# Reordering the second layer norm's transposes around the last attention unit, hoisting the next batch's norm statistics, and splitting the norm semaphores per norm

A Trainium2 kernel in raw Bass, reviewed for correctness before it was run.

## The reference

~~~python
import numpy as np
import jax
import jax.numpy as jnp
def _softmax(x, axis=-1):
    return jax.nn.softmax(x, axis=axis)
def _gelu(x):
    return jax.nn.gelu(x, approximate=True)
def _silu(x):
    return jax.nn.silu(x)
def _sigmoid(x):
    return jax.nn.sigmoid(x)
def _layernorm(x, axis=-1, eps=1e-05):
    m = jnp.mean(x, axis=axis, keepdims=True)
    v = jnp.var(x, axis=axis, keepdims=True)
    return (x - m) / jnp.sqrt(v + eps)
def _scatter_add(tgt, idx, src, axis=0):
    return tgt.at[idx].add(src)
def _segment_sum(src, seg, n):
    return jax.ops.segment_sum(src, seg, n)
kernel_name = 'mk_adaln_d1_jaxref_r8_32c2e7'
def setup_inputs(seed: int=0):
    np.random.seed(seed)
    _w = jnp.asarray
    def _L0_attn_setup():
        import jax, jax.numpy as jnp
        import numpy as np
        EMBED_DIM = 256
        NUM_HEADS = 16
        HEAD_DIM = EMBED_DIM // NUM_HEADS
        D_K = 128
        SCALE = 1.0 / float(np.sqrt(HEAD_DIM))
        LAYER_DEPTH = 6 / 12
        BATCH, SEQ = (2, 256)
        key = jax.random.key(seed)
        ks = jax.random.split(key, 8)
        return {'hidden_states': jax.random.normal(ks[0], (BATCH, SEQ, EMBED_DIM), jnp.float32), 'c_attn_w': jax.random.normal(ks[1], (EMBED_DIM, 3 * EMBED_DIM), jnp.float32) * 0.02, 'c_attn_b': jax.random.normal(ks[2], (3 * EMBED_DIM,), jnp.float32) * 0.02, 'c_proj_w': jax.random.normal(ks[3], (EMBED_DIM, EMBED_DIM), jnp.float32) * 0.02, 'c_proj_b': jax.random.normal(ks[4], (EMBED_DIM,), jnp.float32) * 0.02, 'cam_gate': jax.random.normal(ks[5], (D_K,), jnp.float32) * 0.1, 'cam_w0': jax.random.normal(ks[6], (1,), jnp.float32), 'cam_w1': jax.random.normal(ks[7], (1,), jnp.float32)}
    _L0_attn_in = _L0_attn_setup()
    def _L0_ffn_setup():
        import jax, jax.numpy as jnp
        import numpy as np
        L, N, E, H, K = (256, 8, 256, 1024, 8)
        key = jax.random.key(seed)
        ks = jax.random.split(key, 6)
        return {'x': jax.random.normal(ks[0], (L, N, E), dtype=jnp.float32), 'proj1': jax.random.normal(ks[1], (H, E), dtype=jnp.float32) * 0.02, 'proj1_bias': jax.random.normal(ks[2], (H,), dtype=jnp.float32) * 0.02, 'proj2': jax.random.normal(ks[3], (E, H), dtype=jnp.float32) * 0.02, 'proj2_bias': jax.random.normal(ks[4], (E,), dtype=jnp.float32) * 0.02, 'gate_w': jax.random.normal(ks[5], (E, K), dtype=jnp.float32)}
    _L0_ffn_in = _L0_ffn_setup()
    _L0_c = _w((lambda *s: np.random.randn(*s).astype(np.float32) * 0.05)(2, 256))
    _L0_wmod = _w((lambda *s: np.random.randn(*s).astype(np.float32) * 0.05)(256, 6 * 256) * 256 ** (-0.5))
    _d = {'L0_attn_hidden_states': _L0_attn_in['hidden_states'], 'L0_attn_c_attn_w': _L0_attn_in['c_attn_w'], 'L0_attn_c_attn_b': _L0_attn_in['c_attn_b'], 'L0_attn_c_proj_w': _L0_attn_in['c_proj_w'], 'L0_attn_c_proj_b': _L0_attn_in['c_proj_b'], 'L0_attn_cam_gate': _L0_attn_in['cam_gate'], 'L0_attn_cam_w0': _L0_attn_in['cam_w0'], 'L0_attn_cam_w1': _L0_attn_in['cam_w1'], 'L0_ffn_proj1': _L0_ffn_in['proj1'], 'L0_ffn_proj1_bias': _L0_ffn_in['proj1_bias'], 'L0_ffn_proj2': _L0_ffn_in['proj2'], 'L0_ffn_proj2_bias': _L0_ffn_in['proj2_bias'], 'L0_ffn_gate_w': _L0_ffn_in['gate_w'], 'L0_c': _L0_c, 'L0_wmod': _L0_wmod}
    _x0 = _d['L0_attn_hidden_states']
    _d['L0_attn_hidden_states'] = jax.random.normal(jax.random.fold_in(jax.random.key(seed), 1), (2, 1024, 256), dtype=_x0.dtype)
    del _x0
    return _d
def reference(L0_attn_hidden_states, L0_attn_c_attn_w, L0_attn_c_attn_b, L0_attn_c_proj_w, L0_attn_c_proj_b, L0_attn_cam_gate, L0_attn_cam_w0, L0_attn_cam_w1, L0_ffn_proj1, L0_ffn_proj1_bias, L0_ffn_proj2, L0_ffn_proj2_bias, L0_ffn_gate_w, L0_c, L0_wmod):
    def _L0_attn_ref(hidden_states, c_attn_w, c_attn_b, c_proj_w, c_proj_b, cam_gate, cam_w0, cam_w1):
        import jax, jax.numpy as jnp
        import numpy as np
        EMBED_DIM = 256
        NUM_HEADS = 16
        HEAD_DIM = EMBED_DIM // NUM_HEADS
        D_K = 128
        SCALE = 1.0 / float(np.sqrt(HEAD_DIM))
        LAYER_DEPTH = 6 / 12
        BATCH, SEQ = (2, 256)
        qkv = hidden_states @ c_attn_w + c_attn_b
        Q, K, V = jnp.split(qkv, 3, axis=2)
        attn_scores = jnp.einsum('bse,bte->bst', Q, K) * SCALE
        Q_cam, K_cam, V_cam = (Q[:, :, :D_K], K[:, :, :D_K], V[:, :, :D_K])
        base_A = jax.lax.stop_gradient(jax.nn.softmax(jnp.einsum('bsd,btd->bst', Q_cam, K_cam) * SCALE, axis=-1))
        layer_weight = jax.nn.sigmoid(cam_w0[0] + cam_w1[0] * LAYER_DEPTH)
        cam_ctx = jnp.einsum('bst,btd->bsd', base_A, V_cam)
        cam_bias = jnp.einsum('bsd,btd->bst', jnp.tanh(cam_ctx * cam_gate), K_cam)
        cam_bias = cam_bias * (SCALE * layer_weight)
        final_attn = jax.nn.softmax(attn_scores + cam_bias, axis=-1)
        context = jnp.einsum('bst,bte->bse', final_attn, V)
        output = context @ c_proj_w + c_proj_b
        return output
    def _L0_ffn_ref(x, proj1, proj1_bias, proj2, proj2_bias, gate_w):
        import jax, jax.numpy as jnp
        import numpy as np
        L, N, E, H, K = (256, 8, 256, 1024, 8)
        dst = jnp.argmax(jnp.einsum('lne,ek->lnk', x, gate_w), axis=-1)
        h = jax.nn.gelu(jnp.einsum('lne,he->lnh', x, proj1) + proj1_bias, approximate=False)
        out = jnp.einsum('lnh,eh->lne', h, proj2) + proj2_bias
        del dst
        return out
    x = L0_attn_hidden_states
    mod = (_silu(L0_c) @ L0_wmod).reshape(L0_c.shape[0], 6, 1, -1)
    sa, ca, ga, sb, cb, gb = (mod[:, 0], mod[:, 1], mod[:, 2], mod[:, 3], mod[:, 4], mod[:, 5])
    ga = (2 * (ga >= 0) - 1) * jnp.maximum(jnp.abs(ga), 0.25)
    gb = (2 * (gb >= 0) - 1) * jnp.maximum(jnp.abs(gb), 0.25)
    h = _layernorm(x, axis=-1) * (1 + ca) + sa
    x = x + ga * _L0_attn_ref(h, L0_attn_c_attn_w, L0_attn_c_attn_b, L0_attn_c_proj_w, L0_attn_c_proj_b, L0_attn_cam_gate, L0_attn_cam_w0, L0_attn_cam_w1)
    h = _layernorm(x, axis=-1) * (1 + cb) + sb
    x = x + gb * _L0_ffn_ref(h, L0_ffn_proj1, L0_ffn_proj1_bias, L0_ffn_proj2, L0_ffn_proj2_bias, L0_ffn_gate_w)
    return x
_drawn_inputs = setup_inputs
def setup_inputs(seed=0):
    import zlib
    import numpy as np
    out = dict(_drawn_inputs(seed))
    spreads = {}
    factors = {'L0_attn_c_attn_w': 8.0,
     'L0_attn_c_attn_b': 8.0,
     'L0_attn_c_proj_w': 8.0,
     'L0_attn_c_proj_b': 21.408,
     'L0_attn_cam_gate': 8.0,
     'L0_ffn_proj1_bias': 57.953,
     'L0_ffn_proj2_bias': 21.4,
     'L0_ffn_proj1': 3.682,
     'L0_ffn_proj2': 3.164}
    for name, (base, spread) in spreads.items():
        noise = np.random.default_rng([zlib.crc32(name.encode()), seed]).standard_normal(out[name].shape)
        drawn = base * np.exp(spread * noise) if base else spread * noise
        out[name] = jnp.asarray(drawn.astype(out[name].dtype))
    for name, factor in factors.items():
        out[name] = (out[name] * factor).astype(out[name].dtype)
    return out
~~~

## The kernel before

This version passed the check below.

Parts that the change does not touch are left out, as marked.

~~~python
import concourse.bass as bass
from concourse import mybir
from contextlib import ExitStack
F32 = mybir.dt.float32
F32R = mybir.dt.float32r
ACT = mybir.ActivationFunctionType
ALU = mybir.AluOpType
AX = mybir.AxisListType
P = 128
B, S, E, H = 2, 1024, 256, 1024
DK = 128
EC, HC = E // P, H // P
T = S // P
HALF = 512
TH = HALF // P
QSCALE = 0.25
EPS = 1e-5
DEPTH = 0.5
NV = DK + E
UNITS = 2 * T
C_CT, C_BQ, C_BK, C_BVC, C_BV, C_GATE, C_B1, C_W0, C_W1 = 0, 4, 6, 8, 9, 11, 12, 20, 21
NCOLS = 22
def adaln_block_kernel(nc, x, cols, wmod, w_attn, wv_t, wp, rows, w1_t, w2_t, out):
# ... lines 24 to 27 left out
    with ctx:
        def sb(name, shape, dt=F32, scope=ctx):
            return scope.enter_context(nc.sbuf_tensor(name, shape, dt))
        def sem(name):
            return ctx.enter_context(nc.semaphore(name))
# ... lines 33 to 41 left out
        gate_bias = sb("gate_bias", [P, 1])
        minus_half = sb("minus_half", [P, TH])
        modc = sb("modc", [P, B, 8])
        gates = sb("gates", [P, B, 2, E])
# ... lines 46 to 49 left out
        w2_hi, w2_lo = (sb(f"w2_{n}", [P, HC, E], F32R) for n in ("hi", "lo"))
        bst = sb("bst", [P, T, 6])
        mv = sb("mv", [P, T, 2])
        ve = sb("ve", [P, T])
        rstd = sb("rstd", [P, T])
        xn = sb("xn", [P, TH, E])
        h32 = sb("h32", [P, 2, HALF])
# ... lines 57 to 59 left out
        v_hi, v_lo = (sb(f"v_{n}", [P, T, NV], F32R) for n in ("hi", "lo"))
        nmax = sb("nmax", [P, UNITS])
        rsum = sb("rsum", [P, UNITS])
        rinv = sb("rinv", [P, UNITS])
        th = sb("th", [P, 2, 2 * P])
        o1 = sb("o1", [P, 2, E])
# ... lines 66 to 84 left out
        s_ps = [ctx.enter_context(nc.psum_tensor(f"s_ps{i}", [P, 2 * HALF], F32)) for i in range(2)]
        t_ps = [ctx.enter_context(nc.psum_tensor(f"t_ps{i}", [P, HALF], F32)) for i in range(2)]
        a_ps = [ctx.enter_context(nc.psum_tensor(f"a_ps{i}", [P, HALF], F32)) for i in range(2)]
        def s_bank(k):
            return s_ps[k // 2][:, (k % 2) * HALF:(k % 2 + 1) * HALF]
        def f(ap):
            return ap.bitcast(F32)
        cols_in, wmod1_in, wmod2_in, wqk_in, wv_in, wvt_in, wp_in, rows_in, w1_in, w2_in = (
            sem(n) for n in ("cols_in", "wmod1_in", "wmod2_in", "wqk_in", "wv_in", "wvt_in", "wp_in", "rows_in",
                             "w1_in", "w2_in"))
        x_in = [sem(f"x_in{i}") for i in range(2 * B)]
        const_ready, ident_ready, bias_ready, lw_ready, exps_ready, plus1_ready, recip_ready, sct_ready, silu_ready, \
            mod1_psum, mod2_psum, mod_copied, mod_ready, gate_psum, gate_copied, gates_spread, gate_abs, gate_sign, gate_floor, \
            wvp_psum, row_psum, row_added, const_other, consts_ready, wqk_hi_ready, wqk_lo_ready, \
            wv_hi_ready, wv_lo_ready, wffn_hi, wffn_lo = (
                sem(n) for n in ("const_ready", "ident_ready", "bias_ready", "lw_ready", "exps_ready", "plus1_ready",
                                 "recip_ready", "sct_ready", "silu_ready", "mod1_psum", "mod2_psum", "mod_copied",
                                 "mod_ready", "gate_psum", "gate_copied", "gates_spread", "gate_abs", "gate_sign", "gate_floor",
                                 "wvp_psum", "row_psum", "row_added", "const_other", "consts_ready",
                                 "wqk_hi_ready", "wqk_lo_ready", "wv_hi_ready", "wv_lo_ready", "wffn_hi", "wffn_lo"))
        per = {}
        def lsem(name, n):
            s = sem(name)
            per[s] = n
            return s
        bst_ready = lsem("bst_ready", 4)
        mv_ready = lsem("mv_ready", 4)
        ve_ready = lsem("ve_ready", 4)
        rstd_ready = lsem("rstd_ready", 4)
        xn_ready = lsem("xn_ready", 4)
        ht_psum = lsem("ht_psum", 8)
        h32_ready = lsem("h32_ready", 8)
        hhi_ready = lsem("hhi_ready", 8)
        hlo_ready = lsem("hlo_ready", 8)
        qk_psum = lsem("qk_psum", 8)
        qk32_ready = lsem("qk32_ready", 8)
        qkhi_ready = lsem("qkhi_ready", 8)
        qklo_ready = lsem("qklo_ready", 8)
        v_psum = lsem("v_psum", T)
        vhi_ready = lsem("vhi_ready", T)
        vlo_ready = lsem("vlo_ready", T)
        s_psum = lsem("s_psum", UNITS)
        nmax_ready = lsem("nmax_ready", UNITS)
        exp_ready = lsem("exp_ready", UNITS)
        rinv_ready = lsem("rinv_ready", UNITS)
        pnorm_ready = lsem("pnorm_ready", T)
        t_psum = lsem("t_psum", 2 * UNITS)
        pthi_ready = lsem("pthi_ready", 2 * UNITS)
        ptlo_ready = lsem("ptlo_ready", 2 * UNITS)
        ctx_psum = lsem("ctx_psum", T // 2)
        tanh_ready = lsem("tanh_ready", T // 2)
        qcam_ready = lsem("qcam_ready", T)
        qphi_ready = lsem("qphi_ready", T // 2)
        qplo_ready = lsem("qplo_ready", T // 2)
# ... lines 139 to 154 left out
        def mm3(o, st_hi, st_lo, mv_hi, mv_lo, first=True, last=True):
            nc.tensor.matmul(o, st_hi, mv_hi, start=first, stop=False)
            nc.tensor.matmul(o, st_hi, mv_lo, start=False, stop=False)
            return nc.tensor.matmul(o, st_lo, mv_hi, start=False, stop=last)
        def fillers(b, s):
            prep = {0: [("gate", 0)], 1: [("mod", 1)], 2: [("row", 0)]} if b == 0 else {}
            work = {0: [("v", 3)], 1: [("v", 4)], 2: [("v", 5)], 3: [("v", 6), ("qk", 4)], 4: [("v", 7), ("qk", 5)],
                    5: [("qk", 6)], 6: [("qk", 7)]}
            late = {5 + 2 * p: [("ctx", p)] for p in range(T // 2)}
            return work.get(s, []) + prep.get(s, []) + late.get(s, [])
        A_JOBS = [(0, "wvp", 0)]
        for b in range(B):
            A_JOBS += [(b, "v", t) for t in range(3)]
            for s in range(UNITS):
                A_JOBS += [(b, *job) for job in fillers(b, s) if job[0] != "mod"]
            A_JOBS += [(b, "pv", i) for i in range(T)] + [(b, "f2", t) for t in range(T)]
        A_READ_OUT = {"v": vlo_ready, "qk": qk32_ready, "ctx": tanh_ready, "pv": o1_ready, "f2": t2_ready,
                      "wvp": wv_lo_ready, "gate": gate_copied, "row": row_added}
        T_JOBS = []
        for b in range(B):
            if b == 0:
                T_JOBS += [(0, "mod", 0)]
            T_JOBS += [(b, "h", r) for r in range(4)]
            if b == 0:
                T_JOBS += [(0, "mod", 1)]
            T_JOBS += [(b, "p", n) for n in range(2 * UNITS)] + [(b, "h", r) for r in range(4, 8)]
        T_READ_OUT = {"h": h32_ready, "p": ptlo_ready, "mod": mod_copied}
        def a_bank(b, kind, k):
            return a_ps[A_JOBS.index((b, kind, k)) % 2]
        def t_bank(b, kind, k):
            return t_ps[T_JOBS.index((b, kind, k)) % 2]
        def read_out(jobs, signals, job):
            n = jobs.index(job)
            if n < 2:
                return None
            b, kind, k = jobs[n - 2]
            s = signals[kind]
            return s, b * per.get(s, 0) + k + 1
        def gelu_of(n):
            return prob[:, (n % 6) // 2, (n % 2) * HALF:(n % 2 + 1) * HALF]
        def own_half(b):
            return slice(b * P // B, (b + 1) * P // B)
        def other_half(b):
            return own_half(B - 1 - b)
        def add_result(eng, e, b, t):
            wait(eng, t2_ready, b, t + 1)
            wait(eng, x2c_ready, b, t + 1)
            xt = x_all[:, b * T + t, :]
            e.tensor_tensor(xt, xt, o1[:, t % 2, :], ALU.add).then_inc(y_ready, 1)
        QK_JOBS = [(0, 0), (2, 0), (2, 1), (0, 1), (1, 0), (3, 0), (1, 1), (3, 1)]
        block = ctx.enter_context(nc.Block())
# ... lines 206 to 223 left out
            load_x(3)
            sp.wait_ge(gate_floor, 2)
            for b in range(B):
                src = gate_own[own_half(b), :].rearrange("p (v n) -> p v n", v=2)
                for half in (own_half(b), other_half(b)):
                    sp.dma_start(gates[half, b, :, :], src).then_inc(gates_spread, 16)
            wait(sp, v_psum, 0, T)
            wait(sp, qk_psum, 0, 8)
            sp.dma_start(w1_raw[:, :, :], w1_t.rearrange("(c p) n -> p c n", p=P)).then_inc(w1_in, 16)
            sp.dma_start(w2_raw[:, :, :], w2_t.rearrange("(c p) n -> p c n", p=P)).then_inc(w2_in, 16)
            for b in range(B):
                for t in range(T):
                    wait(sp, y_ready, b, t + 1)
                    sp.dma_start(out_v[:, b * T + t, :], x_all[:, b * T + t, :]).then_inc(y_out, 16)
            sp.wait_ge(y_out, 16 * B * T)
        @block.gpsimd
        def _(pool):
            G = nc.gpsimd
            G.memset(ident[:, :], 0.0).then_inc(const_ready, 1)
            G.memset(minus_half[:, :], -0.5).then_inc(const_ready, 1)
            pool.wait_ge(const_ready, 2)
            G.affine_select(out=ident[:, :], in_=ident[:, :], compare_op=ALU.not_equal, fill=1.0,
                            base=0, pattern=[[-1, P]], channel_multiplier=1).then_inc(ident_ready, 1)
            def inv_std(b, n):
                h = slice((n % 2) * TH, (n % 2 + 1) * TH)
                wait(pool, ve_ready, b, n + 1)
                G.tensor_tensor(rstd[:, h], ve[:, h], minus_half[:, :], ALU.pow).then_inc(rstd_ready, 1)
            def divide_by_sum(b, u):
                wait(pool, rinv_ready, b, u + 1)
                G.tensor_scalar(prob[:, u % 3, :], prob[:, u % 3, :], rinv[:, u:u + 1], 1.0,
                                ALU.mult, ALU.mult).then_inc(pnorm_ready, 1)
            def split_ffn(n):
                src, hi, lo, arrived = (w1_raw, w1_hi, w1_lo, w1_in) if n < 4 else (w2_raw, w2_hi, w2_lo, w2_in)
                src, hi, lo = (a[:, :, :].rearrange("p c n -> p (c n)")[:, (n % 4) * HALF:(n % 4 + 1) * HALF]
                               for a in (src, hi, lo))
                pool.wait_ge(arrived, 16)
                G.tensor_scalar(hi, src, 1.0, 1.0, ALU.mult, ALU.mult).then_inc(wffn_hi, 1)
                pool.wait_ge(wffn_hi, n + 1)
                G.tensor_tensor(lo, src, f(hi), ALU.subtract).then_inc(wffn_lo, 1)
            def attn_const(b, t):
                pool.wait_ge(consts_ready, 1)
                wait(pool, xn_ready, b, 1 + t // TH)
                xt = x_all[:, b * T + t, :]
                G.tensor_tensor(xt, xt, consts[:, b, 0, :], ALU.add).then_inc(xc_ready, 1)
            def attn_residual(b, t):
                wait(pool, o1_ready, b, t + 1)
                wait(pool, xc_ready, b, t + 1)
                xt = x_all[:, b * T + t, :]
                G.tensor_tensor(xt, xt, o1[:, t % 2, :], ALU.add).then_inc(x2_ready, 1)
            def ffn_const(b, t):
                wait(pool, xn_ready, b, 3 + t // TH)
                xt = x_all[:, b * T + t, :]
                G.tensor_tensor(xt, xt, consts[:, b, 1, :], ALU.add).then_inc(x2c_ready, 1)
            def floor_gates():
                pool.wait_ge(gate_copied, 1)
                G.tensor_scalar(gate_sgn, gate_own, 0.0, -0.5, ALU.is_ge, ALU.add).then_inc(gate_sign, 1)
                pool.wait_ge(gate_sign, 1)
                G.tensor_tensor(gate_own, gate_own, gate_sgn, ALU.mult).then_inc(gate_abs, 1)
                pool.wait_ge(gate_abs, 1)
                G.tensor_scalar(gate_own, gate_own, 4.0, 0.5, ALU.mult, ALU.max).then_inc(gate_floor, 1)
                pool.wait_ge(gate_floor, 1)
                G.tensor_tensor(gate_own, gate_own, gate_sgn, ALU.mult).then_inc(gate_floor, 1)
            def finish_consts():
                pool.wait_ge(row_added, 1)
                pool.wait_ge(gates_spread, 16 * 2 * B)
                G.tensor_tensor(consts[:, 1, :, :], consts[:, 0, :, :], gates[:, 1, :, :], ALU.mult).then_inc(const_other, 1)
                pool.wait_ge(const_other, 1)
                G.tensor_tensor(consts[:, 0, :, :], consts[:, 0, :, :], gates[:, 0, :, :], ALU.mult).then_inc(consts_ready, 1)
            inv_std(0, 0)
            pool.wait_ge(wqk_hi_ready, 1)
            G.tensor_tensor(wqk_lo[:, :, :], wattn_raw[:, :, 0:2 * E], f(wqk_hi[:, :, :]), ALU.subtract)\
                .then_inc(wqk_lo_ready, 1)
            inv_std(0, 1)
            for b in range(B):
                for s in range(UNITS):
                    if s < T:
                        divide_by_sum(b, s)
                    if b == 0 and s == 1:
                        floor_gates()
                    if b == 0 and s == 4:
                        finish_consts()
                    if b == 0 and s >= T:
                        split_ffn(s - T)
                    if s >= 10:
                        attn_const(b, s - 10)
                    if s >= 11:
                        attn_residual(b, s - 11)
                attn_const(b, 6)
                inv_std(b, 2)
                attn_residual(b, 5)
                attn_const(b, 7)
                attn_residual(b, 6)
                attn_residual(b, 7)
                for t in range(TH):
                    ffn_const(b, t)
                inv_std(b, 3)
                for t in range(TH):
                    if b + 1 < B and t in (1, 2):
                        inv_std(b + 1, t - 1)
                    add_result(pool, G, b, t)
                for t in range(TH, T):
                    ffn_const(b, t)
                for t in range(TH, T if b + 1 < B else T - 1):
                    add_result(pool, G, b, t)
        @block.scalar
        def _(act):
            A = nc.scalar.activation
            act.wait_ge(cols_in, 16)
            A(exps[:, 0:EC * B], cols_sb[:, C_CT:C_CT + EC * B], ACT.Exp, scale=-1.0).then_inc(exps_ready, 1)
            act.wait_ge(lw_ready, 1)
            A(exps[:, EC * B:EC * B + 1], lw_arg[:, :], ACT.Exp, scale=-1.0).then_inc(exps_ready, 1)
            act.wait_ge(wqk_in, 16)
            A(wqk_hi[:, :, :], wattn_raw[:, :, 0:2 * E], ACT.Copy).then_inc(wqk_hi_ready, 1)
            def affine(b, r):
                wait(act, ht_psum, b, r + 1)
                if r >= 2 or b:
                    act.wait_ge(hlo_ready, b * 8 + r - 1)
                act.wait_ge(mod_ready, 1 + r // 4)
                v = 4 * (r // 4) + r % 2
                A(h32[:, r % 2, :], t_bank(b, "h", r)[:, :], ACT.Identity,
                  scale=modc[:, b, v + 2:v + 3], bias=modc[:, b, v:v + 1]).then_inc(h32_ready, 1)
            def qk_bias(b, j):
                m, h = QK_JOBS[j]
                wait(act, qk_psum, b, j + 1)
# ... lines 348 to 358 left out
            def prob_high(b, u):
                for g in range(2):
                    wait(act, t_psum, b, 2 * u + g + 1)
                    if b == 0 and u == 0:
                        act.wait_ge(wv_lo_ready, 1)
                    A(pt_hi[:, (u // 2) % 2, 4 * g:4 * g + 4, (u % 2) * P:(u % 2 + 1) * P],
                      t_bank(b, "p", 2 * u + g)[:, :].rearrange("p (t n) -> p t n", n=P),
                      ACT.Copy).then_inc(pthi_ready, 1)
            def softmax_exp(b, u):
                wait(act, nmax_ready, b, u + 1)
                if b and u < 3:
                    wait(act, glo_ready, b - 1, 2 * HC)
                if u >= 3:
# ... lines 372 to 382 left out
                A(gate_own[:, :], a_bank(0, "gate", 0)[:, :], ACT.Copy).then_inc(gate_copied, 1)
            def gelu(b, n):
                wait(act, f1_psum, b, n + 1)
                if n >= 6:
                    wait(act, glo_ready, b, n - 5)
                A(gelu_of(n), s_bank(n % 4), ACT.Gelu,
                  bias=cols_sb[:, C_B1 + n % HC:C_B1 + n % HC + 1]).then_inc(gelu_ready, 1)
                wait(act, gelu_ready, b, n + 1)
                A(gt_hi[:, n % HC, :], gelu_of(n), ACT.Copy).then_inc(ghi_ready, 1)
            affine(0, 0)
            affine(0, 1)
            for b in range(B):
                if b == 0:
                    act.wait_ge(wv_in, 16)
                    A(wv_hi[:, :, 0:DK], wattn_raw[:, :, 2 * E:2 * E + DK], ACT.Copy)
                    act.wait_ge(wvp_psum, 1)
                    A(wv_hi[:, :, DK:NV], a_bank(0, "wvp", 0)[:, :].rearrange("p (c n) -> p c n", c=EC), ACT.Copy)\
                        .then_inc(wv_hi_ready, 1)
                    affine(0, 2)
                    affine(0, 3)
                for j in range(0 if b == 0 else 1, 4):
                    qk_bias(b, j)
                    if j >= 1:
                        v_high(b, j - 1)
                for s in range(UNITS + 2):
                    if s >= 2:
                        prob_high(b, s - 2)
                    if s < 2:
                        v_high(b, 3 + s)
                    if s < UNITS:
                        softmax_exp(b, s)
                        for kind, k in fillers(b, s):
                            if kind == "v" and s >= 2:
                                v_high(b, k)
                            if kind == "qk":
                                qk_bias(b, k)
                            if kind == "ctx":
                                cam_tanh(b, k)
                            if kind == "gate":
                                copy_gates()
                affine(b, 4)
                affine(b, 5)
                for n in range(HC):
                    gelu(b, n)
                affine(b, 6)
                affine(b, 7)
                if b + 1 < B:
                    affine(b + 1, 0)
                    affine(b + 1, 1)
                for n in range(HC, 2 * HC):
                    gelu(b, n)
                if b + 1 < B:
                    affine(b + 1, 2)
                    affine(b + 1, 3)
                    qk_bias(b + 1, 0)
                    A(lw_scr[:, :], lw_arg[:, :], ACT.Exp)
        @block.vector
        def _(dve):
            V = nc.vector
            dve.wait_ge(cols_in, 16)
            V.tensor_scalar(lw_arg[:, :], cols_sb[:, C_W1:C_W1 + 1], DEPTH, cols_sb[:, C_W0:C_W0 + 1],
                            ALU.mult, ALU.add).then_inc(lw_ready, 1)
            V.tensor_scalar(bq_scaled[:, :], cols_sb[:, C_BQ:C_BQ + 2], QSCALE, None, ALU.mult)
            V.tensor_tensor(gate_bias[:, :], cols_sb[:, C_BVC:C_BVC + 1], cols_sb[:, C_GATE:C_GATE + 1], ALU.mult)
            V.tensor_copy(bvb[:, :, :], cols_sb[:, C_BV:C_BV + 2].rearrange("p (c a) -> p c a", a=1)
                          .to_broadcast([P, EC, P])).then_inc(bias_ready, 1)
            dve.wait_ge(exps_ready, 2)
            V.tensor_scalar(exps[:, :], exps[:, :], 1.0, None, ALU.add).then_inc(plus1_ready, 1)
            dve.wait_ge(plus1_ready, 1)
            V.reciprocal(exps[:, :], exps[:, :]).then_inc(recip_ready, 1)
            dve.wait_ge(recip_ready, 1)
            V.tensor_tensor(sct[:, :, :], cols_sb[:, C_CT:C_CT + EC * B].rearrange("p (c b) -> p c b", b=B),
                            exps[:, 0:EC * B].rearrange("p (c b) -> p c b", b=B), ALU.mult).then_inc(sct_ready, 1)
            V.tensor_scalar(lw_scaled[:, :], exps[:, EC * B:EC * B + 1], QSCALE, None, ALU.mult)
            dve.wait_ge(sct_ready, 1)
            V.tensor_copy(scb[:, :, :, :].rearrange("p c b n -> p (c b) n"),
                          sct[:, :, :].rearrange("p c b -> p (c b)").rearrange("p (m a) -> p m a", a=1)
                          .to_broadcast([P, EC * B, P // B])).then_inc(silu_ready, 1)
            def norm_stats(b, n):
                h = n % 2
                if n < 2:
                    dve.wait_ge(x_in[2 * b + h], 16)
                for t in range(h * TH, (h + 1) * TH):
                    if n >= 2:
                        wait(dve, x2_ready, b, t + 1)
                    last = V.bn_stats(bst[:, t, :], x_all[:, b * T + t, :])
                last.then_inc(bst_ready, 1)
                wait(dve, bst_ready, b, n + 1)
                for t in range(h * TH, (h + 1) * TH):
                    last = V.bn_aggr(mv[:, t, :], bst[:, t, :])
                last.then_inc(mv_ready, 1)
                wait(dve, mv_ready, b, n + 1)
                V.tensor_scalar(ve[:, h * TH:(h + 1) * TH], mv[:, h * TH:(h + 1) * TH, 1], EPS, None, ALU.add)\
                    .then_inc(ve_ready, 1)
            def norm_apply(b, n):
                h = n % 2
                wait(dve, rstd_ready, b, n + 1)
                if n or b:
                    dve.wait_ge(ht_psum, b * 8 + 2 * n)
                for t in range(TH):
                    j = h * TH + t
                    last = V.tensor_scalar(xn[:, t, :], x_all[:, b * T + j, :], mv[:, j, 0:1], rstd[:, j:j + 1],
                                           ALU.subtract, ALU.mult)
                last.then_inc(xn_ready, 1)
            def h_split(b, r):
                h, c = (r // 2) % 2, r % 2
                wait(dve, h32_ready, b, r + 1)
                if b == 0 and r == 4:
                    dve.wait_ge(wffn_lo, 8)
                dst = (slice(None), c, slice(h * HALF, (h + 1) * HALF))
                V.tensor_copy(ht_hi[dst], h32[:, r % 2, :]).then_inc(hhi_ready, 1)
                wait(dve, hhi_ready, b, r + 1)
                V.tensor_tensor(ht_lo[dst], h32[:, r % 2, :], f(ht_hi[dst]), ALU.subtract).then_inc(hlo_ready, 1)
            def qk_split(b, j):
                m, h = QK_JOBS[j]
                hi, lo = (q_hi, q_lo) if m < 2 else (k_hi, k_lo)
                dst = (slice(None), m % 2, slice(h * HALF, (h + 1) * HALF))
                wait(dve, qk32_ready, b, j + 1)
                V.tensor_copy(hi[dst], f32s[:, j % 3, :]).then_inc(qkhi_ready, 1)
                wait(dve, qkhi_ready, b, j + 1)
                V.tensor_tensor(lo[dst], f32s[:, j % 3, :], f(hi[dst]), ALU.subtract).then_inc(qklo_ready, 1)
            def v_low(b, t):
# ... lines 505 to 530 left out
            def attn_gated(b, i):
# ... lines 532 to 538 left out
                V.scalar_tensor_tensor(o1[:, i % 2, :], a_bank(b, "pv", i)[:, 0:E], rinv[:, T + i:T + i + 1],
                                       gates[:, b, 0, :], ALU.mult, ALU.mult).then_inc(o1_ready, 1)
            def ffn_gated(b, i):
                wait(dve, f2_psum, b, i + 1)
                if i >= 2:
# ... lines 544 to 552 left out
            def mod_columns(n):
# ... lines 554 to 558 left out
                V.tensor_scalar(c, c, 1.0, None, ALU.add).then_inc(mod_ready, 1)
            norm_stats(0, 0)
            norm_apply(0, 0)
            mod_columns(0)
            norm_stats(0, 1)
            h_split(0, 0)
            h_split(0, 1)
            norm_apply(0, 1)
            for b in range(B):
                if b == 0:
                    dve.wait_ge(wv_hi_ready, 1)
                    V.tensor_tensor(wv_lo[:, :, 0:DK], wattn_raw[:, :, 2 * E:2 * E + DK], f(wv_hi[:, :, 0:DK]), ALU.subtract)
                    V.tensor_tensor(wv_lo[:, :, DK:NV], a_bank(0, "wvp", 0)[:, :].rearrange("p (c n) -> p c n", c=EC),
                                    f(wv_hi[:, :, DK:NV]), ALU.subtract).then_inc(wv_lo_ready, 1)
                    h_split(0, 2)
                    h_split(0, 3)
                for j in range(0 if b == 0 else 1, 4):
                    qk_split(b, j)
                    if j >= 1:
                        v_low(b, j - 1)
                for s in range(UNITS + 2):
                    if s < UNITS:
                        row_max(b, s)
                    if s < 2:
                        v_low(b, 3 + s)
                    if s >= 2:
                        prob_low(b, s - 2)
                    if s < UNITS:
                        row_recip(b, s)
                    if s == UNITS:
                        norm_apply(b, 2)
                    if s >= T + 3:
                        attn_gated(b, s - T - 3)
                    if s < UNITS:
                        for kind, k in fillers(b, s):
                            if kind == "v" and s >= 2:
                                v_low(b, k)
                            if kind == "qk":
                                qk_split(b, k)
                            if kind == "ctx":
                                q_update(b, k)
                            if kind == "mod":
                                mod_columns(k)
                            if kind == "row":
                                dve.wait_ge(rows_in, 16)
                                dve.wait_ge(row_psum, 1)
                                V.tensor_tensor(consts[:, 0, 0, :], a_bank(0, "row", 0)[:, 0:E], consts[:, 0, 0, :],
                                                ALU.add).then_inc(row_added, 1)
                    if s == UNITS - 1:
                        norm_stats(b, 2)
                h_split(b, 4)
                h_split(b, 5)
                attn_gated(b, T - 1)
                for n in range(HC):
                    gelu_low(b, n)
                    if n == 0:
                        norm_stats(b, 3)
                    if n == 3:
                        norm_apply(b, 3)
                h_split(b, 6)
                h_split(b, 7)
                ffn_gated(b, 0)
                if b + 1 < B:
                    norm_stats(b + 1, 0)
                ffn_gated(b, 1)
                if b + 1 < B:
                    norm_stats(b + 1, 1)
                    norm_apply(b + 1, 0)
                for t in range(2, TH):
                    ffn_gated(b, t)
                if b + 1 < B:
                    h_split(b + 1, 0)
                    h_split(b + 1, 1)
                for n in range(HC, 2 * HC):
                    gelu_low(b, n)
                    if b + 1 < B and n == HC:
                        norm_apply(b + 1, 1)
                if b + 1 < B:
                    h_split(b + 1, 2)
                    h_split(b + 1, 3)
                    qk_split(b + 1, 0)
                for t in range(TH, T):
                    ffn_gated(b, t)
            wait(dve, y_ready, B - 1, T - 1)
            add_result(dve, V, B - 1, T - 1)
        @block.tensor
        def _(pe):
            M = nc.tensor.matmul
            def a_free(b, kind, k):
                if (w := read_out(A_JOBS, A_READ_OUT, (b, kind, k))) is not None:
                    pe.wait_ge(*w)
            def t_free(b, kind, k):
                if (w := read_out(T_JOBS, T_READ_OUT, (b, kind, k))) is not None:
                    pe.wait_ge(*w)
            def modulation(n):
# ... lines 654 to 681 left out
            def bias_row():
# ... lines 683 to 686 left out
                last.then_inc(row_psum, 1)
            def h_transpose(b, r):
                wait(pe, xn_ready, b, r // 2 + 1)
                t_free(b, "h", r)
# ... lines 691 to 718 left out
            def scores(b, u):
# ... lines 720 to 728 left out
                if u == T:
                    wait(pe, qklo_ready, b, 8)
                if u >= T and u % 2 == 0:
                    wait(pe, qplo_ready, b, (u - T) // 2 + 1)
                chunks = 1 if u < T else EC
# ... lines 734 to 766 left out
            def ffn_up(b, n):
# ... lines 768 to 770 left out
                if n < 4:
                    wait(pe, exp_ready, b, UNITS - 1 + n // 2)
                else:
                    wait(pe, gelu_ready, b, n - 3)
# ... lines 775 to 782 left out
                n = slice((i % TH) * P, (i % TH + 1) * P)
                for c in range(c0, c1):
                    if i % TH == 0:
                        wait(pe, glo_ready, b, (i // TH) * HC + c + 1)
                    last = mm3(a_bank(b, "f2", i)[:, 0:E], gt_hi[:, c, n], gt_lo[:, c, n], w2_hi[:, c, :],
                               w2_lo[:, c, :], c == 0, c == HC - 1)
                if c1 == HC:
                    last.then_inc(f2_psum, 1)
            modulation(0)
            pe.wait_ge(ident_ready, 1)
            h_transpose(0, 0)
            h_transpose(0, 1)
            fold_projection()
            pe.wait_ge(wqk_lo_ready, 1)
            qk_project(0, 0)
            h_transpose(0, 2)
            h_transpose(0, 3)
            for b in range(B):
                for j in range(1, 4):
                    qk_project(b, j)
                    if b == 0 and j == 1:
                        pe.wait_ge(wv_lo_ready, 1)
                    if j >= 1:
                        v_project(b, j - 1)
                for s in range(UNITS + 2):
                    if s < UNITS:
                        scores(b, s)
                    if s >= 2:
                        transpose_probs(b, s - 2)
                    if s < UNITS:
                        for kind, k in fillers(b, s):
                            if kind == "v":
                                v_project(b, k)
                            if kind == "qk":
                                qk_project(b, k)
                            if kind == "ctx":
                                cam_context(b, k)
                            if kind == "mod":
                                modulation(k)
                            if kind == "gate":
                                gate_rows()
                            if kind == "row":
                                bias_row()
                    if s >= T + 3:
                        attend(b, s - T - 3)
                h_transpose(b, 4)
                h_transpose(b, 5)
                attend(b, T - 1)
                if b == 0:
                    pe.wait_ge(wffn_lo, 8)
                for n in range(HC):
                    ffn_up(b, n)
                ffn_down(b, 0, 0, 4)
                ffn_down(b, 1, 0, 4)
                h_transpose(b, 6)
                h_transpose(b, 7)
                ffn_down(b, 0, 4, HC)
                ffn_down(b, 1, 4, HC)
                for i in range(2, TH):
                    ffn_down(b, i, 0, HC)
                if b + 1 < B:
                    h_transpose(b + 1, 0)
                    h_transpose(b + 1, 1)
                for n in range(HC, 2 * HC):
                    ffn_up(b, n)
                if b + 1 < B:
                    h_transpose(b + 1, 2)
                    h_transpose(b + 1, 3)
                    qk_project(b + 1, 0)
                ffn_down(b, TH, 0, 4)
                ffn_down(b, TH + 1, 0, 4)
                ffn_down(b, TH, 4, HC)
# ... lines 855 to 857 left out
def kernel(L0_attn_hidden_states, L0_attn_c_attn_w, L0_attn_c_attn_b, L0_attn_c_proj_w, L0_attn_c_proj_b,
# ... lines 859 to 885 left out
    args = [nc.dram_tensor(n, a.shape, mybir.dt.from_np(a.dtype), kind="ExternalInput").ap() for n, a in arrays.items()]
    out = nc.dram_tensor("out", (B, S, E), F32, kind="ExternalOutput").ap()
# ... lines 888 to 891 left out
~~~

## The change

The change shortens the hand-over from attention to the feed-forward part. The two transposes of the second norm's first half (`h` jobs 4 and 5) now run ahead of the last probability unit on the tensor and scalar engines, and job 4 also on the vector engine, so `ht` is ready sooner for `ffn_up`. The next batch's first-norm statistics move into the gelu phase, and their inverse standard deviations are computed earlier on GpSimd. Because the two norms of adjacent batches now interleave, `bst_ready`, `mv_ready`, `ve_ready` and `rstd_ready` each become a pair, one per norm.

~~~diff
--- before.py
+++ after.py
@@ -106,12 +106,10 @@
         def lsem(name, n):
             s = sem(name)
             per[s] = n
             return s
-        bst_ready = lsem("bst_ready", 4)
-        mv_ready = lsem("mv_ready", 4)
-        ve_ready = lsem("ve_ready", 4)
-        rstd_ready = lsem("rstd_ready", 4)
+        bst_ready, mv_ready, ve_ready, rstd_ready = (
+            [lsem(f"{name}{norm}_ready", 2) for norm in (1, 2)] for name in ("bst", "mv", "ve", "rstd"))
         xn_ready = lsem("xn_ready", 4)
         ht_psum = lsem("ht_psum", 8)
         h32_ready = lsem("h32_ready", 8)
         hhi_ready = lsem("hhi_ready", 8)
@@ -176,9 +174,10 @@
                 T_JOBS += [(0, "mod", 0)]
             T_JOBS += [(b, "h", r) for r in range(4)]
             if b == 0:
                 T_JOBS += [(0, "mod", 1)]
-            T_JOBS += [(b, "p", n) for n in range(2 * UNITS)] + [(b, "h", r) for r in range(4, 8)]
+            T_JOBS += [(b, "p", n) for n in range(2 * UNITS - 2)] + [(b, "h", 4), (b, "h", 5)]
+            T_JOBS += [(b, "p", n) for n in range(2 * UNITS - 2, 2 * UNITS)] + [(b, "h", 6), (b, "h", 7)]
         T_READ_OUT = {"h": h32_ready, "p": ptlo_ready, "mod": mod_copied}
         def a_bank(b, kind, k):
             return a_ps[A_JOBS.index((b, kind, k)) % 2]
         def t_bank(b, kind, k):
@@ -245,10 +244,10 @@
             G.affine_select(out=ident[:, :], in_=ident[:, :], compare_op=ALU.not_equal, fill=1.0,
                             base=0, pattern=[[-1, P]], channel_multiplier=1).then_inc(ident_ready, 1)
             def inv_std(b, n):
                 h = slice((n % 2) * TH, (n % 2 + 1) * TH)
-                wait(pool, ve_ready, b, n + 1)
-                G.tensor_tensor(rstd[:, h], ve[:, h], minus_half[:, :], ALU.pow).then_inc(rstd_ready, 1)
+                wait(pool, ve_ready[n // 2], b, n % 2 + 1)
+                G.tensor_tensor(rstd[:, h], ve[:, h], minus_half[:, :], ALU.pow).then_inc(rstd_ready[n // 2], 1)
             def divide_by_sum(b, u):
                 wait(pool, rinv_ready, b, u + 1)
                 G.tensor_scalar(prob[:, u % 3, :], prob[:, u % 3, :], rinv[:, u:u + 1], 1.0,
                                 ALU.mult, ALU.mult).then_inc(pnorm_ready, 1)
@@ -315,12 +314,14 @@
                 attn_residual(b, 6)
                 attn_residual(b, 7)
                 for t in range(TH):
                     ffn_const(b, t)
+                if b + 1 < B:
+                    inv_std(b + 1, 0)
                 inv_std(b, 3)
+                if b + 1 < B:
+                    inv_std(b + 1, 1)
                 for t in range(TH):
-                    if b + 1 < B and t in (1, 2):
-                        inv_std(b + 1, t - 1)
                     add_result(pool, G, b, t)
                 for t in range(TH, T):
                     ffn_const(b, t)
                 for t in range(TH, T if b + 1 < B else T - 1):
@@ -404,8 +405,11 @@
                     qk_bias(b, j)
                     if j >= 1:
                         v_high(b, j - 1)
                 for s in range(UNITS + 2):
+                    if s == UNITS + 1:
+                        affine(b, 4)
+                        affine(b, 5)
                     if s >= 2:
                         prob_high(b, s - 2)
                     if s < 2:
                         v_high(b, 3 + s)
@@ -419,10 +423,8 @@
                             if kind == "ctx":
                                 cam_tanh(b, k)
                             if kind == "gate":
                                 copy_gates()
-                affine(b, 4)
-                affine(b, 5)
                 for n in range(HC):
                     gelu(b, n)
                 affine(b, 6)
                 affine(b, 7)
@@ -465,19 +467,19 @@
                 for t in range(h * TH, (h + 1) * TH):
                     if n >= 2:
                         wait(dve, x2_ready, b, t + 1)
                     last = V.bn_stats(bst[:, t, :], x_all[:, b * T + t, :])
-                last.then_inc(bst_ready, 1)
-                wait(dve, bst_ready, b, n + 1)
+                last.then_inc(bst_ready[n // 2], 1)
+                wait(dve, bst_ready[n // 2], b, n % 2 + 1)
                 for t in range(h * TH, (h + 1) * TH):
                     last = V.bn_aggr(mv[:, t, :], bst[:, t, :])
-                last.then_inc(mv_ready, 1)
-                wait(dve, mv_ready, b, n + 1)
+                last.then_inc(mv_ready[n // 2], 1)
+                wait(dve, mv_ready[n // 2], b, n % 2 + 1)
                 V.tensor_scalar(ve[:, h * TH:(h + 1) * TH], mv[:, h * TH:(h + 1) * TH, 1], EPS, None, ALU.add)\
-                    .then_inc(ve_ready, 1)
+                    .then_inc(ve_ready[n // 2], 1)
             def norm_apply(b, n):
                 h = n % 2
-                wait(dve, rstd_ready, b, n + 1)
+                wait(dve, rstd_ready[n // 2], b, n % 2 + 1)
                 if n or b:
                     dve.wait_ge(ht_psum, b * 8 + 2 * n)
                 for t in range(TH):
                     j = h * TH + t
@@ -580,10 +582,14 @@
                     if s < UNITS:
                         row_max(b, s)
                     if s < 2:
                         v_low(b, 3 + s)
+                    if s == UNITS + 1:
+                        h_split(b, 4)
                     if s >= 2:
                         prob_low(b, s - 2)
+                    if s == UNITS + 1:
+                        h_split(b, 5)
                     if s < UNITS:
                         row_recip(b, s)
                     if s == UNITS:
                         norm_apply(b, 2)
@@ -605,25 +611,24 @@
                                 V.tensor_tensor(consts[:, 0, 0, :], a_bank(0, "row", 0)[:, 0:E], consts[:, 0, 0, :],
                                                 ALU.add).then_inc(row_added, 1)
                     if s == UNITS - 1:
                         norm_stats(b, 2)
-                h_split(b, 4)
-                h_split(b, 5)
                 attn_gated(b, T - 1)
+                if b + 1 < B:
+                    norm_stats(b + 1, 0)
                 for n in range(HC):
                     gelu_low(b, n)
                     if n == 0:
                         norm_stats(b, 3)
                     if n == 3:
                         norm_apply(b, 3)
+                if b + 1 < B:
+                    norm_stats(b + 1, 1)
                 h_split(b, 6)
+                ffn_gated(b, 0)
                 h_split(b, 7)
-                ffn_gated(b, 0)
-                if b + 1 < B:
-                    norm_stats(b + 1, 0)
                 ffn_gated(b, 1)
                 if b + 1 < B:
-                    norm_stats(b + 1, 1)
                     norm_apply(b + 1, 0)
                 for t in range(2, TH):
                     ffn_gated(b, t)
                 if b + 1 < B:
@@ -804,8 +809,11 @@
                         pe.wait_ge(wv_lo_ready, 1)
                     if j >= 1:
                         v_project(b, j - 1)
                 for s in range(UNITS + 2):
+                    if s == UNITS + 1:
+                        h_transpose(b, 4)
+                        h_transpose(b, 5)
                     if s < UNITS:
                         scores(b, s)
                     if s >= 2:
                         transpose_probs(b, s - 2)
@@ -824,10 +832,8 @@
                             if kind == "row":
                                 bias_row()
                     if s >= T + 3:
                         attend(b, s - T - 3)
-                h_transpose(b, 4)
-                h_transpose(b, 5)
                 attend(b, T - 1)
                 if b == 0:
                     pe.wait_ge(wffn_lo, 8)
                 for n in range(HC):
~~~

## The check

The check is the build for the chip, then a run in the instruction-level simulator with its race detector on. The run must end, and the outputs must be finite and agree with the reference within bounds. The ways it can end:

A. it passes
B. a data race: two accesses to the same memory (SBUF, PSUM or DRAM) that nothing orders, a PSUM bank conflict among them
C. a semaphore race: a wait that different increments can meet, or an increment or clear that is not ordered with a wait and can change what the wait sees
D. deadlock or hang: instructions wait on each other for ever, whether the build finds the cycle, the simulator stops, or the run times out
E. NaN or inf turns up in an output or on the way
F. wrong values: finite, but they differ from the reference by more than the check allows
G. a read of memory that was never written or still holds another tile's data, or an access out of bounds
H. the build refuses the kernel: no space, an operand or instruction that the hardware rules do not allow, or a check of the builder such as low-precision accumulation
I. the chip stops the program with an error

## The review, before the run

**Split semaphores.** Each is declared with 2 increments per batch and waited at `b * 2 + n % 2 + 1`.
- The vector engine issues norm 1 as (0,0), (0,1), (1,0), (1,1) and norm 2 as (0,2), (0,3), (1,2), (1,3).
- GpSimd's `inv_std` calls keep the same order within each norm.
- `norm_apply(1,0)` waits for `rstd_ready[0]` ≥ 3, which only `inv_std(1,0)` can supply. With one shared counter, (1,0) ahead of (0,3) would have broken this.
- Four more semaphores come out of the 256 on the core, of which some are reserved.

**Shared statistics, half 0.** `norm_stats(1,0)` overwrites `bst/mv/ve[0:4]`.
- The last reader of `mv` is `norm_apply(0,2)`, earlier on the same engine. It is also ordered by semaphores through `xn_ready`, the transpose and `h32_ready`.
- `ve[0:4]` was read by `inv_std(0,2)`, whose `rstd_ready[1]` increment `norm_apply(0,2)` awaited.
- `rstd[0:4]` is rewritten by `inv_std(1,0)` after `ve_ready[0]` ≥ 3, so after that apply.

**Shared statistics, half 1.** `norm_stats(1,1)` follows the gelu loop, hence follows `norm_apply(0,3)` at `n == 3`. That apply waited for `inv_std(0,3)`. `inv_std(1,1)` waits for `ve_ready[0]` ≥ 4. Between `norm_stats(1,0)` and `norm_apply(1,0)`, only half 1 is touched. The input is guarded by `dve.wait_ge(x_in[2 * b + h], 16)`, and all loads are issued early on SP.

**PSUM banks of `T_JOBS`.** In batch 0, `p0` has index 6, `h4` 36, `h5` 37, `p30` 38, `p31` 39, `h6` 40 and `h7` 41. PE now issues exactly this order. The `read_out` waits become:
- `h4`: `ptlo_ready` ≥ 29.
- `h5`: `ptlo_ready` ≥ 30.
- `p30`: `h32_ready` ≥ 5.
- `p31`: `h32_ready` ≥ 6.
- `h6` and `h7`: `ptlo_ready` ≥ 31 and 32.

Each names the final reader of that bank. Batch 1 starts at index 42, so parity holds, and it adds 8 to `h32_ready` and 32 to `ptlo_ready`.

**Deadlock at `s == UNITS + 1`.** This is the place of least trust.
- PE `h_transpose(b,4)` needs `xn_ready` from `norm_apply(b,2)`, at `s == 16` on the vector engine.
- That needs `inv_std(b,2)`, which comes after `attn_residual(b,4)` on GpSimd. The residual needs `attn_gated(b,4)` at `s == 15` and PE `attend(b,4)`, also at 15.
- Nothing in this chain needs unit 15's transposes or `attend(b,6)`.
- ACT then runs affine 4, affine 5 and `prob_high(15)`, matching PE's order.
- The vector engine runs split 4, `prob_low(15)`, split 5. Affine 4 and 5 need `hlo_ready` ≥ 3 and 4 within the batch, both old. No cycle remains.

**Deadlock in the gelu phase.**
- GpSimd runs `inv_std(1,0)`, `inv_std(0,3)`, `inv_std(1,1)`, then `add_result`. The vector engine produces their `ve` values in that order.
- `ffn_gated(0,0)` now precedes `h_split(0,7)`. It waits for `f2_psum`, which PE raises after `h_transpose(0,7)` and without needing that split.
- `ffn_gated(0,2)` comes after `norm_stats(1,1)`, so `add_result(0,0)` can be reached.

**`ht` reuse.** `h_split(0,4)` keeps `dve.wait_ge(wffn_lo, 8)`. That wait appears to protect raw FFN weights sharing this memory. `split_ffn(7)` precedes `inv_std(0,2)` on GpSimd, so the earlier wait cannot block. All `qk` and `v` readers of `ht` finished around `s == 6`.

**Other buffers.**
- `h32`: affine 6 and 7 wait for `hlo_ready` of splits 4 and 5. `affine(1,0)` waits for 7 and `affine(1,1)` for 8.
- `xn`: `norm_apply(b,3)` waits for `ht_psum` ≥ 8b + 6, and `norm_apply(1,0)` for 8.
- `prob`: `gelu(b,0)` reuses slot 0 only after `f1_psum`, which follows `transpose_probs(15)` in PE order.
- `pt`: unit 15 reuses unit 11's slot, read by `attend(3)` at `s == 14`.
- `o1`: `norm_stats(b,3)` waits for `x2_ready` 8 before `ffn_gated(b,0)`.

**Numerics and build.** No operand, dtype, shape or formula changes. What remains is hidden code that might use an old semaphore name or rely on the old order; none is apparent.

Chances: A 90%, B 3%, C 1%, D 3%, E 0.5%, F 1%, G 0.5%, H 0.8%, I 0.2%.

Forecast: A.

## The result

The version passed the check.

## An earlier try

An earlier version of this change deadlocked:

~~~text
DeadlockException: Deadlock detected!
simulate(): machine quiescent with 57 timeline(s) still parked — deadlock:
  core 0 I-1272: parked on SemWait { wait: SyncWait { sync_type: semaphore, id: 144, ant_name: Some("bst_ready"), wait_mode: sem_ge_imm, wait_value: Some(5), wait_reg: None }, receive_overhead_ns: 7 }
  core 0 I-1273: parked on DeviceAcquire { device: Engine { engine: DVE, component: WAIT_STAGE }, role: OTHER, parts: DeviceParts { mask: 65535, mode: 0 } }
  core 0 I-1274: parked on DeviceAcquire { device: Engine { engine: DVE, component: WAIT_STAGE }, role: OTHER, parts: DeviceParts { mask: 65535, mode: 0 } }
  core 0 I-1275: parked on DeviceAcquire { device: Engine { engine: DVE, component: WAIT_STAGE }, role: OTHER, parts: DeviceParts { mask: 65535, mode: 0 } }
  core 0 I-1277: parked on DeviceAcquire { device: Engine { engine: DVE, component: WAIT_STAGE }, role: OTHER, parts: DeviceParts { mask: 65535, mode: 0 } }
  core 0 I-1279: parked on DeviceAcquire { device: Engine { engine: DVE, component: WAIT_STAGE }, role: OTHER, parts: DeviceParts { mask: 65535, mode: 0 } }
[cut]
~~~

From that version to this one:

~~~diff
--- before.py
+++ after.py
@@ -101,22 +101,20 @@
                                  "recip_ready", "sct_ready", "silu_ready", "mod1_psum", "mod2_psum", "mod_copied",
                                  "mod_ready", "gate_psum", "gate_copied", "gates_spread", "gate_abs", "gate_sign", "gate_floor",
                                  "wvp_psum", "row_psum", "row_added", "const_other", "consts_ready",
                                  "wqk_hi_ready", "wqk_lo_ready", "wv_hi_ready", "wv_lo_ready", "wffn_hi", "wffn_lo"))
         per = {}
         def lsem(name, n):
             s = sem(name)
             per[s] = n
             return s
-        bst_ready = lsem("bst_ready", 4)
-        mv_ready = lsem("mv_ready", 4)
-        ve_ready = lsem("ve_ready", 4)
-        rstd_ready = lsem("rstd_ready", 4)
+        bst_ready, mv_ready, ve_ready, rstd_ready = (
+            [lsem(f"{name}{norm}_ready", 2) for norm in (1, 2)] for name in ("bst", "mv", "ve", "rstd"))
         xn_ready = lsem("xn_ready", 4)
         ht_psum = lsem("ht_psum", 8)
         h32_ready = lsem("h32_ready", 8)
         hhi_ready = lsem("hhi_ready", 8)
         hlo_ready = lsem("hlo_ready", 8)
         qk_psum = lsem("qk_psum", 8)
         qk32_ready = lsem("qk32_ready", 8)
         qkhi_ready = lsem("qkhi_ready", 8)
         qklo_ready = lsem("qklo_ready", 8)
@@ -241,20 +239,20 @@
         def _(pool):
             G = nc.gpsimd
             G.memset(ident[:, :], 0.0).then_inc(const_ready, 1)
             G.memset(minus_half[:, :], -0.5).then_inc(const_ready, 1)
             pool.wait_ge(const_ready, 2)
             G.affine_select(out=ident[:, :], in_=ident[:, :], compare_op=ALU.not_equal, fill=1.0,
                             base=0, pattern=[[-1, P]], channel_multiplier=1).then_inc(ident_ready, 1)
             def inv_std(b, n):
                 h = slice((n % 2) * TH, (n % 2 + 1) * TH)
-                wait(pool, ve_ready, b, n + 1)
-                G.tensor_tensor(rstd[:, h], ve[:, h], minus_half[:, :], ALU.pow).then_inc(rstd_ready, 1)
+                wait(pool, ve_ready[n // 2], b, n % 2 + 1)
+                G.tensor_tensor(rstd[:, h], ve[:, h], minus_half[:, :], ALU.pow).then_inc(rstd_ready[n // 2], 1)
             def divide_by_sum(b, u):
                 wait(pool, rinv_ready, b, u + 1)
                 G.tensor_scalar(prob[:, u % 3, :], prob[:, u % 3, :], rinv[:, u:u + 1], 1.0,
                                 ALU.mult, ALU.mult).then_inc(pnorm_ready, 1)
             def split_ffn(n):
                 src, hi, lo, arrived = (w1_raw, w1_hi, w1_lo, w1_in) if n < 4 else (w2_raw, w2_hi, w2_lo, w2_in)
                 src, hi, lo = (a[:, :, :].rearrange("p c n -> p (c n)")[:, (n % 4) * HALF:(n % 4 + 1) * HALF]
                                for a in (src, hi, lo))
                 pool.wait_ge(arrived, 16)
@@ -464,29 +462,29 @@
                           .to_broadcast([P, EC * B, P // B])).then_inc(silu_ready, 1)
             def norm_stats(b, n):
                 h = n % 2
                 if n < 2:
                     dve.wait_ge(x_in[2 * b + h], 16)
                 for t in range(h * TH, (h + 1) * TH):
                     if n >= 2:
                         wait(dve, x2_ready, b, t + 1)
                     last = V.bn_stats(bst[:, t, :], x_all[:, b * T + t, :])
-                last.then_inc(bst_ready, 1)
-                wait(dve, bst_ready, b, n + 1)
+                last.then_inc(bst_ready[n // 2], 1)
+                wait(dve, bst_ready[n // 2], b, n % 2 + 1)
                 for t in range(h * TH, (h + 1) * TH):
                     last = V.bn_aggr(mv[:, t, :], bst[:, t, :])
-                last.then_inc(mv_ready, 1)
-                wait(dve, mv_ready, b, n + 1)
+                last.then_inc(mv_ready[n // 2], 1)
+                wait(dve, mv_ready[n // 2], b, n % 2 + 1)
                 V.tensor_scalar(ve[:, h * TH:(h + 1) * TH], mv[:, h * TH:(h + 1) * TH, 1], EPS, None, ALU.add)\
-                    .then_inc(ve_ready, 1)
+                    .then_inc(ve_ready[n // 2], 1)
             def norm_apply(b, n):
                 h = n % 2
-                wait(dve, rstd_ready, b, n + 1)
+                wait(dve, rstd_ready[n // 2], b, n % 2 + 1)
                 if n or b:
                     dve.wait_ge(ht_psum, b * 8 + 2 * n)
                 for t in range(TH):
                     j = h * TH + t
                     last = V.tensor_scalar(xn[:, t, :], x_all[:, b * T + j, :], mv[:, j, 0:1], rstd[:, j:j + 1],
                                            ALU.subtract, ALU.mult)
                 last.then_inc(xn_ready, 1)
             def h_split(b, r):
                 h, c = (r // 2) % 2, r % 2
~~~

## Why

**The earlier try decides the main point.** It differs from this version only in the semaphores. The reordering was already in it, with one `bst_ready = lsem("bst_ready", 4)`. It stopped with an instruction parked on `bst_ready`, `wait_value: Some(5)`.

With four per batch, `wait(dve, bst_ready, b, n + 1)` asks for `b * 4 + n + 1`, and only (1,0) gives 5. The vector engine issues (0,0), (0,1), (0,2), (1,0), (0,3). So (1,0) raises the counter to 4 and waits for 5. The waiter is in `norm_stats(1, 0)`. The holder, the increment in `norm_stats(0, 3)`, stands later in the same vector program, inside the gelu loop at `n == 0`. The engine waits for its own future.

**The pair.** Each semaphore now counts one norm, two per batch, and its wait is `b * 2 + n % 2 + 1`. Within one norm the vector order is (0,0), (0,1), (1,0), (1,1) or (0,2), (0,3), (1,2), (1,3). Each wait value then equals the count made by its own increment. `xn_ready` can stay single, because `norm_apply` still runs (0,2), (0,3), (1,0).

Splitting only `bst_ready` and `mv_ready` would have moved the fault. `norm_stats(1, 0)` would add the fourth `ve_ready`, while `inv_std(1, 0)` waited for 5, which `norm_stats(0, 3)` would add later. `inv_std(1, 0)` would then add the fourth `rstd_ready`, the count `norm_apply(0, 3)` waits for, before `inv_std(0, 3)` had run: a race on `rstd` half 1 instead of a hang (not run).

**GpSimd order.** It runs `inv_std(1, 0)`, `inv_std(0, 3)`, `inv_std(1, 1)`, then `add_result`. The vector engine makes the three `ve` values in that order. With `inv_std(1, 1)` ahead of `inv_std(0, 3)`, GpSimd would wait for `norm_stats(1, 1)`. That comes after `norm_apply(0, 3)` in the vector program, which waits for `inv_std(0, 3)`: a cycle (not run).

**Transpose banks.** In batch 0, p0 has index 6, so h4, h5, p30, p31, h6, h7 take 36 to 41. `read_out` looks two jobs back. `h4` waits for `ptlo_ready` 29, `p30` for `h32_ready` 5, `h6` for `ptlo_ready` 31.

Moving the PE calls without `T_JOBS` would leave h4 at 38. It would wait for `ptlo_ready` 31, whose source, `transpose_probs(b, 15)`, stands later on PE: a hang (not run). The scalar engine needs the same order: `affine(b, 4)` and `affine(b, 5)` precede `prob_high(b, 15)`, because p30 and p31 wait for them.

**Statistics buffers.** `norm_stats(1, 0)` rewrites half 0 of `bst`, `mv` and `ve` only after `norm_apply(0, 2)` in vector order. That apply waited for `rstd_ready[1]`, so `inv_std(0, 2)` had finished with `ve`. `inv_std(1, 0)` overwrites `rstd` half 0 only after `ve_ready[0]` reaches 3, raised later than that apply. `norm_stats(1, 1)` follows the gelu loop, hence `norm_apply(0, 3)`.

**Output phase.** `ffn_gated(b, 0)` now precedes `h_split(b, 7)`. PE's first complete `ffn_down` follows `h_transpose(b, 7)` but does not need that split. `norm_stats(b, 3)` has already waited for `x2_ready` 8, so both `o1` slots are free.

**What is not settled.** The bodies of `wait`, `prob_low`, `transpose_probs` and `attend` and parts of `h_transpose` and `ffn_gated` are left out. Their agreement with these counts rests on the pass. The deadlock listing is cut, so six of the 57 parked timelines are seen. No timing is shown, so any gain in speed is not settled.

## On a chip

No run on a chip is shown, and the simulator pass says nothing measured about speed. The Trainium skill's page "ScalarE: Activation LUTs" reports `exp` measured off by up to 165 ULP on trn2 for inputs in [1,2); agreement with the reference on a chip would have to be measured there.

## The review in hindsight

The forecast was right. Two steps decided it: counting each split semaphore in the order in which each engine issues the norms, and numbering `T_JOBS` against PE's new order, with the resulting waits written out (29, 30, 5, 6, 31, 32).

The review also saw why the split was needed: "With one shared counter, (1,0) ahead of (0,3) would have broken this." The earlier try confirms that a shared counter fails in this order. The review tied the remark to `rstd_ready` and `norm_apply(1,0)`, though. The shared counter fails sooner, at `bst_ready` inside `norm_stats(1, 0)`, where the vector engine waits for 5 with only 4 increments made. This does not affect the forecast.

It ranked the deadlock at `s == UNITS + 1` as least trusted and closed it by following the chain from `h_transpose(b,4)` back to `attend(b,4)`. The order of the three `inv_std` calls on GpSimd deserved as much space, since swapping the last two closes a cycle.

## What to carry to other kernels

When work of the next trip is hoisted past work of the current trip, list every counting semaphore that both raise and recount it in the new issue order. Wait values computed from trip and index all match their own increments only if the increments come in that same order. An engine that waits on its own increments, as the Trainium skill's page "VectorE: DVE Perf Modes" gives as one remedy for a same-engine read-after-write, can then deadlock against itself, as the earlier try did. One semaphore for each sequence that stays in order restores the count; the order of the waits across engines and the reuse of the buffers they guard still have to be checked.
